# A change to a kernel

A Trainium2 kernel in raw Bass. Each change is traced through the code before it is run; then its result is given, and at the end why.

## The inputs

From the reference program:

~~~python
kernel_name = 'mk_flamingo_gated_d1_seqx_r4_e969a6'
~~~

The reference program's inputs, by name, type and shape:

~~~text
x: float32 [4, 512, 256]
ctx_1024: float32 [4, 512, 256]
g_xattn: float32 [1]
g_ffn: float32 [1]
L0_xattn_igate_w: float32 [8, 768]
L0_xattn_igate_b: float32 [8]
L0_xattn_fgate_w: float32 [8, 768]
L0_xattn_fgate_b: float32 [8]
L0_xattn_ln_scale: float32 [256]
L0_ffn_gate_w: float32 [8, 256]
L0_ffn_lb_bias: float32 [8]
L0_ffn_w1: float32 [8, 256, 256]
L0_ffn_w2: float32 [8, 256, 256]
L0_ffn_cfc: float32 [256, 256]
L0_ffn_cproj: float32 [256, 256]
~~~

## The kernel

This version passes the check below. Parts that the changes do not touch are left out, as marked.

~~~python
from contextlib import ExitStack
import numpy as np
import concourse.bass as bass
from concourse import mybir
F32 = mybir.dt.float32
I32 = mybir.dt.int32
U32 = mybir.dt.uint32
BF16 = mybir.dt.bfloat16
ALU = mybir.AluOpType
ACT = mybir.ActivationFunctionType
AX = mybir.AxisListType
P = 128
B, S, D = 4, 512, 256
NH, DH = 8, 32
C = S // P
KC = D // P
NBH = B * NH
HG = NH // 4
DV = DH + 1
GV = 4 * DV
E = 8
NE = E + 1
PS = 4
LAG = 2
MIXED = 3
T = B * S
UNIT = 256
HALF = UNIT // P
BLOCKS = T // UNIT + 1
REGION = BLOCKS * UNIT
NU = (2 * T + E * (UNIT - 1)) // UNIT
ROW = 2 * D
CHUNKS = B * C
SEG = CHUNKS * E
XB, YB, HB, GB = 4, 6, 4, 8
DONE = [(2 * P * (t + 1) - E) // UNIT + E for t in range(CHUNKS)]
ADD_LAG, EARLY = 15, 8
RUN = UNIT * E // P
LN_EPS, EPS, W_EPS = 1e-5, 1e-6, 1e-6
SCALE = float(DH) ** -0.5
NEG = -1e30
LOWEST = -3.0e38
HIGHEST = 3.0e38
LEAST = -2.0 ** -126
def gated_block(nc, x, ctx, ctxT, experts, gate_w, gate_b, row, route_w, parts, xs, ys, out):
    es = ExitStack()
    with es:
        def sb(name, shape, dt=F32):
            return es.enter_context(nc.sbuf_tensor(name, shape, dt))
        def sem(name):
            return es.enter_context(nc.semaphore(name))
# ... lines 52 to 61 left out
        def xT_part(b, t):
            return xT_parts[:, (0, 2, 1, 3)[b], t]
# ... lines 64 to 70 left out
        def img(b):
            return img01[:, b] if b < 2 else (img2, img3)[b - 2]
        def row_words(b):
            return img(b).rearrange("p c d -> p (c d)").bitcast(F32).rearrange("p (c d) -> p c d", c=C)
# ... lines 75 to 200 left out
        LOGITS, PLACES, COUNTS, SUMS = 0, 64, 128, (C - 1) * GV
        bank = [es.enter_context(nc.psum_tensor(f"bank{i}", [P, 512], F32)) for i in range(8)]
        l_x = [sem(f"l_x{b}") for b in range(B)]
        l_kT = [sem(f"l_kT{b}") for b in range(B)]
        l_ctx = [sem(f"l_ctx{b}") for b in range(B)]
        l_w = [sem(f"l_w{i}") for i in range(3)]
        l_gate, l_bias, l_consts = sem("l_gate"), sem("l_bias"), sem("l_consts")
# ... lines 208 to 227 left out
        local_ok, masked_ok, carry_ok, state_ok, inter_ok, scaled_ok, comb_ok = (
            sem(n) for n in ("local_ok", "masked_ok", "carry_ok", "state_ok", "inter_ok", "scaled_ok", "comb_ok"))
        hn_ok, stA_ok, mvA_ok, rsA_ok, varA_ok, x1_ok = (
            sem(n) for n in ("hn_ok", "stA_ok", "mvA_ok", "rsA_ok", "varA_ok", "x1_ok"))
        stB_ok, mvB_ok, rsB_ok, xn_ok = (sem(n) for n in ("stB_ok", "mvB_ok", "rsB_ok", "xn_ok"))
        w_hi_ok, w_ok = sem("w_hi_ok"), sem("w_ok")
# ... lines 234 to 254 left out
        def _(sp):
            def load_x(b):
                sp.dma_start(x_all[:, b], x[b].rearrange("(c p) d -> p c d", p=P)).then_inc(l_x[b], 16)
            def load_kT(b):
                sp.dma_start(kT_stage[:, b], ctxT[b].rearrange("(k p) s -> p k s", p=P)).then_inc(l_kT[b], 16)
            def load_expert(b, i):
                sp.dma_start(w_stage[:, i], experts[:, 3 * (b - 1) + i]).then_inc(l_w[i], 16)
# ... lines 262 to 270 left out
            for b in range(B):
                for c in range(C):
                    sp.dma_start(vaug[:, b, c, :, 0:DH], ctx[b, c * P:(c + 1) * P, :].rearrange("p (h d) -> p h d", h=NH))\
                        .then_inc(l_ctx[b], 16)
            for i in range(3):
                load_expert(1, i)
            def pad_group(b, hg):
                for h in range(4):
                    r = h * DH
                    sp.dma_start(q_pad[r:r + DH, :, hg * 4 + h, :], qT2[r:r + DH, :, b, hg, :]).then_inc(l_pad[hg], 16)
# ... lines 281 to 301 left out
            def next_expert(b, i):
                sp.wait_ge(w_ok, 3 * (b - 1) + i + 1)
                load_expert(b + 1, i)
# ... lines 305 to 329 left out
            def store(t):
                sp.wait_ge(y_ok, t + 1)
                sp.dma_start(out[t // C, t % C * P:(t % C + 1) * P], x_all[:, t // C, t % C]).then_inc(stored, 16)
            def first_row_of(u):
                return sp.value_load(row_tab[u:u + 1, 0:1], min_val=0, max_val=E * REGION)
# ... lines 335 to 349 left out
        def _(gp):
# ... lines 351 to 366 left out
            def rsqrt_x(b):
                gp.wait_ge(mv1_ok, b + 1)
                rsqrt(mv1[:, b], rs1[:, b], nb1[:, b], var1_ok, neg1_ok, b + 1, rs1_ok)
# ... lines 370 to 388 left out
            def k_low(b):
                gp.wait_ge(k_hi_ok, 1)
                g.tensor_tensor(kT2[:, 1, b].rearrange("p k s -> p (k s)"), kT_stage[:, b].rearrange("p k s -> p (k s)"),
                                kT2[:, 0, b].rearrange("p k s -> p (k s)"), ALU.subtract).then_inc(k_lo_ok[b], 1)
# ... lines 393 to 413 left out
            g.tensor_tensor(rows[0:32].rearrange("p (c s) -> p c s", c=C),
                            am[:, 0].rearrange("p (c s) -> p c s", c=C),
                            am[:, 1].rearrange("p (c s) -> p c s", c=C)[:, :, P - 1:P].to_broadcast([NBH, C, P]),
                            ALU.add).then_inc(state_row_ok, 1)
            def weigh_keys(b):
                if b >= 2:
                    gp.wait_ge(local_ok, (b - 1) * HG)
                g.tensor_tensor(k_wt[:, b % 2].rearrange("p c (h d) -> p c h d", h=NH),
                                vaug[:, b, 0:C - 1, :, 0:DH],
                                ex[:, 0:C - 1, bass.ds(b * NH, NH)].unsqueeze(3).to_broadcast([P, C - 1, NH, DH]),
                                ALU.mult).then_inc(k_wt_ok, 1)
            norms = [B]
            def attention_root(t):
                gp.wait_ge(mvA_ok, t + 1)
                g.tensor_tensor(mv2[:, 0, :, 1], mv2[:, 0, :, 1], eps_c[:], ALU.add).then_inc(varA_ok, 1)
                gp.wait_ge(varA_ok, t + 1)
                g.tensor_tensor(rs2[:, 0], mv2[:, 0, :, 1], neg_half[:], ALU.pow).then_inc(rsA_ok, 1)
            def expert_norm(t):
                norms[0] += 1
                if t > 0:
                    gp.wait_ge(xn_ok, t)
                    gp.wait_ge(chosen_ok, t)
                gp.wait_ge(mvB_ok, t + 1)
                rsqrt(mv2[:, 1], rs2[:, 1], nb2[:, 1], var1_ok, neg1_ok, norms[0], rsB_ok)
            def row_low(b):
                gp.wait_ge(row_hi_ok, b + 1)
                g.tensor_tensor(img(b)[:, :, D:2 * D], xn_b[b][:], img(b)[:, :, 0:D], ALU.subtract).then_inc(row_ok, 1)
            def send(b, k, c):
                g.indirect_dma_start(
                    out=xs, out_offset=bass.IndirectOffsetOnAxis(ap=slot[:, b, k, c:c + 1].bitcast(U32), axis=0),
                    in_=row_words(b)[:, c, :], in_offset=None).then_inc(sent, 16)
            def send_rows(b, k):
                if k == 0:
                    gp.wait_ge(slot_ok, b + 1)
                    gp.wait_ge(row_hi_ok, b + 1)
                    gp.wait_ge(row_ok, b + 1)
                for c in range(C):
                    send(b, k, c)
            def low_part(b, i):
                e = 3 * (b - 1) + i
                gp.wait_ge(w_hi_ok, e + 1)
                g.tensor_tensor(w_lo[:, e].rearrange("p a k d -> p (a k d)"),
                                w_stage[:, i].rearrange("p a k d -> p (a k d)"),
                                w_hi[:, e].rearrange("p a k d -> p (a k d)"), ALU.subtract).then_inc(w_ok, 1)
            gp.wait_ge(ex_ok, 1)
            gp.wait_ge(l_ctx[0], 16 * C)
            weigh_keys(0)
            g.memset(ones_b[:], 1.0).then_inc(g_step, 1)
            g.memset(least[:], LEAST).then_inc(g_step, 1)
            g.memset(fill_sel[:], 1.0).then_inc(g_step, 1)
            gp.wait_ge(g_step, 14)
            g.affine_select(out=fill_sel[:], in_=fill_sel[:], compare_op=ALU.is_ge, fill=0.0, base=0,
                            pattern=[[-P // E, E]], channel_multiplier=1).then_inc(g_step, 1)
            gp.wait_ge(g_step, 15)
            g.affine_select(out=fill_sel[:], in_=fill_sel[:], compare_op=ALU.is_ge, fill=0.0, base=P // E - 1,
                            pattern=[[P // E, E]], channel_multiplier=-1)
            g.affine_select(out=ltri[:], in_=ones_b[:], compare_op=ALU.is_gt, fill=0.0, base=0,
                            pattern=[[1, P]], channel_multiplier=-1)
            g.affine_select(out=least[:], in_=least[:], compare_op=ALU.is_gt, fill=0.0, base=0,
                            pattern=[[1, E], [-1, E]], channel_multiplier=0)
            g.iota(first_row_i[:], [[REGION, E]], base=0, channel_multiplier=0)
            g.iota(first_block_i[:], [[BLOCKS, E]], base=0, channel_multiplier=0)
            g.iota(unit_no_i[:], [[0, 1]], base=0, channel_multiplier=1)
            g.iota(fill_step_i[:], [[0, 1]], base=0, channel_multiplier=RUN)
            g.iota(run_row_i[:], [[UNIT, E]], base=0, channel_multiplier=0)
            g.iota(unit_row_i[:], [[1, NU]], base=0, channel_multiplier=0)
            g.memset(n_units[:, 0], 0.0)
            g.memset(zeros_s[:], 0.0)
            g.memset(origin[:, SEG:SEG + 1], 2.0 * E * BLOCKS)
            g.memset(turn[:], 1.0).then_inc(g_step, 1)
            gp.wait_ge(g_step, 16)
            g.tensor_copy(first_row[:], first_row_i[:])
            g.tensor_copy(fill_step[:], fill_step_i[:])
            g.tensor_copy(run_row[:], run_row_i[:])
            g.tensor_copy(first_block[:], first_block_i[:])
            g.tensor_copy(unit_no[:], unit_no_i[:])
            g.tensor_copy(unit_row[:], unit_row_i[:])
            g.memset(turn[:].rearrange("p (t e) -> p t e", e=E)[:, :, E - 1:E], 1.0 - E).then_inc(g_step, 1)
            gp.wait_ge(g_step, 17)
            g.memset(turn[:, SEG - 1:SEG], 0.0).then_inc(route_const, 1)
            gp.wait_ge(gain_ok, 1)
            gp.wait_ge(am3_ok, 1)
            gp.wait_ge(mid_ok, 1)
            low_part(1, 0)
            gp.wait_ge(l_ctx[1], 16 * C)
            weigh_keys(1)
            low_part(1, 1)
            low_part(1, 2)
            for i in range(3):
                low_part(2, i)
            attention_root(0)
            for i in range(3):
                low_part(3, i)
            gp.wait_ge(x1_ok, 2)
            gp.wait_ge(l_ctx[2], 16 * C)
            weigh_keys(2)
            expert_norm(0)
            attention_root(1)
            gp.wait_ge(x1_ok, 4)
            row_low(0)
            gp.wait_ge(l_ctx[3], 16 * C)
            weigh_keys(3)
            expert_norm(1)
            send_rows(0, 0)
            attention_root(2)
            send_rows(0, 1)
            gp.wait_ge(x1_ok, 6)
            row_low(1)
            expert_norm(2)
            for b in range(1, B):
                send_rows(b, 0)
                if b == B - 1:
                    gp.wait_ge(fill_row_ok, 1)
                    g.indirect_dma_start(
                        out=xs, out_offset=bass.IndirectOffsetOnAxis(ap=fill_row[:].bitcast(U32), axis=0),
                        in_=qT2[:].rearrange("p t b k s -> p (t b k s)").bitcast(F32), in_offset=None).then_inc(sent, 16)
                send_rows(b, 1)
            gp.wait_ge(slot_y_ok, 1)
            for t in range(CHUNKS):
                for i in range(YB):
                    gp.wait_ge(y_out[i], 16 * len(range(i, DONE[t], YB)))
                if t >= GB:
                    gp.wait_ge(y_ok, t - GB + 1)
                for k in range(2):
                    g.indirect_dma_start(
                        out=y_tok[:, t % GB, k, :], out_offset=None, in_=ys[0:DONE[t] * UNIT],
                        in_offset=bass.IndirectOffsetOnAxis(ap=slot_y[:, t // C, k, t % C:t % C + 1].bitcast(U32), axis=0))\
                        .then_inc(gathered[t % GB], 16)
        @block.tensor
        def _(pe):
            mm = nc.tensor.matmul
            def transpose_q(b):
                if b >= 2:
                    pe.wait_ge(q_lo_ok, KC * (b - 1))
                pe.wait_ge(q_ok, b + 1)
                for k in range(KC):
                    for c in range(C):
                        last = nc.tensor.transpose(bank[2 + 2 * (b % 2) + k][:, c * P:(c + 1) * P],
                                                   q_tok[:, b % 2, c, k * P:(k + 1) * P], ident[:])
                    last.then_inc(qT_psum, 1)
            def gates(b, half, data):
                for k in range(KC):
                    for part in range(2):
                        last = mm(bank[0][:], gate_pad[:, b, half + k].rearrange("p t m -> p (t m)"), data[:, part, b, k, :],
                                  start=(b == 0 and half == KC and k + part == 0),
                                  stop=(b == B - 1 and half == 0 and k + part == KC))
                return last
            def gates_q(b):
                pe.wait_ge(q_lo_ok, KC * (b + 1))
                return gates(b, 0, qT2)
            def gates_ctx(b):
                pe.wait_ge(k_lo_ok[b], 1)
                gates(b, KC, kT2)
            def keep_busy(to, n):
                for _ in range(n):
                    mm(to[:], ident_b[:], mask[:].rearrange("p c s -> p (c s)"), start=True, stop=True)
            pe.wait_ge(ident_ok, 1)
            transpose_q(0)
            pe.wait_ge(pad_ok, 1)
            gates_ctx(0)
            for b in range(1, B):
                transpose_q(b)
                if b < B - 1:
                    gates_ctx(b)
                if b == B - 2:
                    gates_ctx(B - 1)
                gates_q(b - 1)
            gates_q(B - 1).then_inc(gates_ok, 1)
            def head_scores(b, j):
                n = b * NH + j
                free = not isinstance(b, int) or n >= 2
                if free:
                    pe.wait_ge(exp_ok, n - 1)
                pick = pick3[:, bass.ds(n, 1)].to_broadcast([96, P])
                mm(bank[j % 2][:], pick, am3[:, 1, :], start=True, stop=False)
                for c in range(C):
                    mm(bank[j % 2][:, c * P:(c + 1) * P], am3[:, 0, c * P:(c + 1) * P], pick,
                       start=False, stop=False)
                mm(bank[j % 2][:], ident_b[:], mask[:].rearrange("p c s -> p (c s)"),
                   start=False, stop=True).then_inc(d_ok, 1)
                if j % 4 == 0:
                    pe.wait_ge(l_pad[j // 4], 64 + 96 * b)
                if free:
                    pe.wait_ge(p_ok, n - 1)
                for c in range(C):
                    at = slice(c * P, (c + 1) * P)
                    if b > 0:
# ... lines 601 to 607 left out
            def head_values(b, j):
                n = b * NH + j
                pe.wait_ge(p_ok, n + 1)
                if j % 4 == 0 and (not isinstance(b, int) or n > 0):
                    pe.wait_ge(comb_ok, b * HG + j // 4)
                for c in range(C):
                    at = (c % 2) * UNIT + (j % 4) * DV
                    last = mm(bank[4 + c // 2][:, at:at + 4 * DV].rearrange("p (r d) -> p r d", r=4), p_sb[:, j % PS, c * P:(c + 1) * P],
                              vaug[:, b, c, j:j + 1, :].to_broadcast([P, 4, DV]), start=True, stop=True)
                last.then_inc(pv_ok, 1)
            def group_state(b, hg):
                if hg == 0:
                    pe.wait_ge(k_wt_ok, b + 1)
                if isinstance(b, int) and b + hg == 0:
                    pe.wait_ge(decay_ok, 1)
                    pe.wait_ge(ones_v_ok, 1)
                    pe.wait_ge(l_ctx[0], 16 * C)
                    pe.wait_ge(l_bias, 32)
                    for k in range(KC):
# ... lines 627 to 644 left out
            def transpose_x(b, to):
                pe.wait_ge(x1_ok, 2 * (b + 1))
                if b >= 1:
                    pe.wait_ge(xT_f_ok, KC * b)
                for k in range(KC):
                    for c in range(C):
                        last = nc.tensor.transpose(bank[to[k]][:, c * P:(c + 1) * P], x_all[:, b, c, k * P:(k + 1) * P], ident[:])
                    last.then_inc(xT_psum, 1)
            def router(b):
                pe.wait_ge(xT_f_ok, KC * (b + 1))
                for c in range(C):
                    for k in range(KC):
                        last = mm(bank[6 if b == 2 else 7][:, LOGITS + c * E:LOGITS + (c + 1) * E], xT_b[b][:, k, c * P:(c + 1) * P], route_c[:, k, :],
                                  start=(k == 0), stop=(k == KC - 1))
                last.then_inc(logit_psum, 1)
            def places(b):
                to = bank[6 if b == 2 else 7]
                pe.wait_ge(chosen_ok, b + 1)
                flat = chosen[:].rearrange("p c e -> p (c e)")
                mm(to[:, PLACES:PLACES + C * E], ltri[:], flat, start=True, stop=False)
                for c in range(C - 1):
                    n = C - 1 - c
                    mm(to[:, PLACES + (c + 1) * E:PLACES + C * E].rearrange("p (c e) -> p c e", c=n), ones_b[:],
                       chosen[:, c:c + 1, :].to_broadcast([P, n, E]), start=False, stop=(c == C - 2))
                for c in range(C):
                    n = C - c
                    last = mm(to[:, COUNTS + c * E:COUNTS + C * E].rearrange("p (c e) -> p c e", c=n), ones_b[:],
                              chosen[:, c:c + 1, :].to_broadcast([P, n, E]), start=(c == 0), stop=(c == C - 1))
                last.then_inc(pos_psum, 1)
            def batch(b, first):
                for j in range(NH):
                    head_scores(b, j)
                    if b >= 2 and j == 3:
                        pe.wait_ge(centred_ok, 1)
                        router(b - 2)
                    if j % 4 == 0:
                        if b == 3 and j == 0:
                            pe.wait_ge(pos_free, 1)
                        if b >= 2 and j == 4:
                            pe.wait_ge(logit_ok, b - 1)
                        group_state(b, j // 4)
                    if j >= LAG:
                        head_values(b, j - LAG)
                    elif not first:
                        head_values(b - 1, NH + j - LAG)
                    if b >= 2 and j == 1:
                        pe.wait_ge(masked_ok, HG * b + 1)
                        pe.wait_ge(scaled_ok, HG * b)
                        transpose_x(b - 2, (7, 6))
                    if b >= 2 and j == 7:
                        pe.wait_ge(route_const, 1)
                        pe.wait_ge(masked_ok, HG * b + 2)
# ... lines 697 to 700 left out
            pe.wait_ge(a_ok, 1)
            keep_busy(bank[1], 10)
            pe.wait_ge(rows_ok, 1)
            pe.wait_ge(state_row_ok, 1)
            for c in range(C):
                last = nc.tensor.transpose(bank[5][:, c * 96:(c + 1) * 96], rows[:, c * P:(c + 1) * P],
                                           ident[0:96, 0:96])
            last.then_inc(rows_psum, 1)
            keep_busy(bank[1], 8)
            pe.wait_ge(decay_wide_ok, 1)
            pe.wait_ge(sel_ok, 2)
            mm(bank[7][:, 0:4 * B], head_rows[:],
               decay_wide[:].rearrange("r n t -> r (n t)"), start=True, stop=True).then_inc(decay_psum, 1)
            pe.wait_ge(const_ok, 3)
            pe.wait_ge(am3_ok, 1)
            pe.wait_ge(mid_ok, 1)
            pe.wait_ge(am_hi_ok, 2)
            batch(0, True)
            for b in range(1, B):
                pe.wait_ge(l_ctx[b], 16 * C)
            for b in range(1, B):
                batch(b, False)
            def up(b):
                if b == 0:
                    pe.wait_ge(w_ok, 1)
                    pe.wait_ge(exp_ok, B * NH)
                if b == 1:
                    pe.wait_ge(comb_ok, HG * B)
                if b == 2:
                    pe.wait_ge(xT_f_ok, KC * B)
                if b == 3:
                    pe.wait_ge(pos_free, B)
                pe.wait_ge(turned[b], 16 * C)
                for h in range(KC):
                    for k in range(KC):
                        for m, (w, part) in enumerate(((w_hi, 0), (w_hi, 1), (w_lo, 0))):
                            last = mm(bank[shared_banks[b][h]][:], w[:, 0, 0, k, h * P:(h + 1) * P], xT_part(b, part)[:, k, :],
                                      start=(k == 0 and m == 0), stop=(k == KC - 1 and m == MIXED - 1))
                    last.then_inc(up_ok, 1)
            def down(b):
                pe.wait_ge(hi_ok, KC * (b + 1))
                pe.wait_ge(lo_ok, KC * (b + 1))
                for c in range(C):
                    for h in range(KC):
                        for m, (s, w) in enumerate(((sq_hi, w_hi), (sq_hi, w_lo), (sq_lo, w_hi))):
                            at = (c % 2) * D
                            last = mm(bank[shared_banks[b][c // 2]][:, at:at + D],
                                      s[:, b % 2, h, c * P:(c + 1) * P], w[:, 0, 1, h, :],
                                      start=(h == 0 and m == 0), stop=(h == KC - 1 and m == MIXED - 1))
                last.then_inc(down_ok, 1)
            def unit_up(u, e):
                pe.wait_ge(l_unit[u % XB], 16 * (u // XB + 1))
                if u >= 2:
                    pe.wait_ge(u_relu, u - 1)
                for h in range(KC):
                    for k in range(KC):
                        for m, (w, part) in enumerate(((w_hi, 0), (w_hi, 1), (w_lo, 0))):
                            last = mm(bank[u % 2][:, h * UNIT:(h + 1) * UNIT], w[:, e, 0, k, h * P:(h + 1) * P],
                                      xu[:, u % XB, part, k, :],
                                      start=(k == 0 and m == 0), stop=(k == KC - 1 and m == MIXED - 1))
                last.then_inc(u_up, 1)
            def unit_down(u, e):
                pe.wait_ge(u_sq_hi, u + 1)
                pe.wait_ge(u_sq_lo, u + 1)
                if u >= 2:
                    pe.wait_ge(u_y, u - 1)
                for j in range(HALF):
                    for h in range(KC):
                        for m, (s, w) in enumerate(((unit_hi, w_hi), (unit_hi, w_lo), (unit_lo, w_hi))):
                            last = mm(bank[4 + u % 2][:, j * D:(j + 1) * D],
                                      s[:, u % HB, h, j * P:(j + 1) * P], w[:, e, 1, h, :],
                                      start=(h == 0 and m == 0), stop=(h == KC - 1 and m == MIXED - 1))
                last.then_inc(u_down, 1)
            head_values(B - 1, NH - 2)
            head_values(B - 1, NH - 1)
            pe.wait_ge(p_ok, B * NH)
            transpose_x(2, (2, 3))
            up(0)
            pe.wait_ge(scaled_ok, HG * B)
            pe.wait_ge(pos_free, 2)
            router(2)
            up(1)
            places(2)
            transpose_x(3, (2, 3))
            pe.wait_ge(pos_free, 2)
            router(3)
            down(0)
            places(3)
            up(2)
            down(1)
            up(3)
            down(2)
            down(3)
            pe.wait_ge(acc_ok, 2)
            pe.wait_ge(w_ok, NE)
            pe.wait_ge(xT_f_ok, B * KC)
            pe.wait_ge(pos_free, B)
            pe.wait_ge(table_ok, 1)
            of = [pe.value_load(expert_tab[u:u + 1, 0:1], min_val=1, max_val=E) for u in range(2)]
            unit_up(0, of[0])
            for u in range(1, NU + 1):
                if u + 1 < NU:
                    of.append(pe.value_load(expert_tab[u + 1:u + 2, 0:1], min_val=1, max_val=E))
                if u < NU:
                    unit_up(u, of[u])
                if u >= 2:
                    unit_down(u - 2, of[u - 2])
                if u == 2:
                    pe.wait_ge(table_ok, 2)
                    pe.wait_ge(acc_ok, 3)
                    mm(bank[2][:, 0:NU], turn[0:NU, 0:1].to_broadcast([NU, P]), unit_diag[:], start=True, stop=True)\
                        .then_inc(blocks_psum, 1)
            unit_down(NU - 1, of[NU - 1])
        @block.scalar
        def _(act):
            s = nc.scalar
            act.wait_ge(l_consts, 16)
            s.activation(tanhs[:], consts[:, D + E:D + E + 2], ACT.Tanh).then_inc(tanh_ok, 1)
            s.preload_act_table_set("natural_log_exp_and_others")
            def normalise(to, data, rs, nb, done, chunks=range(C)):
                for c in chunks:
                    last = s.activation(to[:, c, :], data[:, c, :], ACT.Identity, bias=nb[:, c:c + 1], scale=rs[:, c:c + 1])
                if done is not None:
                    last.then_inc(done, 1)
            def normalise_x(b):
                act.wait_ge(rs1_ok, b + 1)
                if b >= 2:
                    act.wait_ge(qT_psum, KC * (b - 1))
                normalise(q_tok[:, b % 2], x_all[:, b], rs1[:, b], nb1[:, b], q_ok)
            def high_k(b):
                act.wait_ge(l_kT[b], 16)
                s.activation(kT2[:, 0, b].rearrange("p k s -> p (k s)"), kT_stage[:, b].rearrange("p k s -> p (k s)"),
                             ACT.Copy).then_inc(k_hi_ok, 1)
            normalise_x(0)
            for b in range(B):
                if b == 0:
                    high_k(1)
                if b + 1 < B:
                    normalise_x(b + 1)
                for k in range(KC):
                    act.wait_ge(qT_psum, KC * b + k + 1)
                    s.activation(qT2[:, 0, b, k, :], bank[2 + 2 * (b % 2) + k][:], ACT.Copy).then_inc(q_hi_ok, 1)
            act.wait_ge(gates_ok, 1)
            for gate in (1, 0):
                at = 2 * NBH + gate * NBH
                s.activation(lo_rows[:, gate], bank[0][at:at + NBH, :], ACT.Copy).then_inc(gate_lo_ok, 1)
            act.wait_ge(f_abs_ok, 1)
            s.activation(f_abs, f_abs, ACT.Exp, scale=-1.0).then_inc(f_exp_ok, 1)
            act.wait_ge(f_exp_ok, 1)
            s.activation(f_abs, f_abs, ACT.Ln, bias=1.0).then_inc(f_log_ok, 1)
            act.wait_ge(a_ok, 1)
            s.activation(am3[0:32, 0], am[:, 0], ACT.Copy).then_inc(am_hi_ok, 1)
            act.wait_ge(m_ok, 1)
            s.activation(am[:, 1], f_pre, ACT.Copy, scale=-1.0).then_inc(neg_m_ok, 1)
            act.wait_ge(neg_m_ok, 1)
            s.activation(am3[0:32, 1], am[:, 1], ACT.Copy).then_inc(am_hi_ok, 1)
            act.wait_ge(am_rest_ok, 1)
            act.wait_ge(r1_ok, 1)
            s.activation(am3[32:64], am_rest, ACT.Copy).then_inc(mid_ok, 1)
            act.wait_ge(decay_row_ok, 1)
            s.activation(decay_exp[:], decay_row[:], ACT.Exp).then_inc(decay_exp_ok, 1)
            act.wait_ge(rows_psum, 1)
            s.activation(ex[:].rearrange("p c r -> p (c r)"), bank[5][:, 0:C * 96], ACT.Exp).then_inc(ex_ok, 1)
            act.wait_ge(decay_psum, 1)
            s.activation(decay[:].rearrange("p n t -> p (n t)"), bank[7][:, 0:4 * B], ACT.Copy).then_inc(decay_ok, 1)
            def head_exp(b, j):
                n = b * NH + j
                act.wait_ge(d_ok, n + 1)
                if not isinstance(b, int) or n >= 2:
                    act.wait_ge(p_ok, n - 1)
                s.activation(d_sb[:, j % 2, :], bank[j % 2][:], ACT.Exp).then_inc(exp_ok, 1)
            def high_part(b, i):
                e = 3 * (b - 1) + i
                act.wait_ge(l_w[i], 16 * b)
                s.activation(w_hi[:, e].rearrange("p a k d -> p (a k d)"),
                             w_stage[:, i].rearrange("p a k d -> p (a k d)"), ACT.Copy).then_inc(w_hi_ok, 1)
            def state_blocks(b, hg):
                n = b * HG + hg
                act.wait_ge(local_ok, n + 1)
                if n == 0:
                    act.wait_ge(centred_ok, 1)
                if b > 0:
                    act.wait_ge(state_lo_ok, n - 1)
                for h in range(4):
                    r = h * DH
                    last = s.activation(state[r:r + DH, hg, :, h * DV:(h + 1) * DV],
                                        bank[7][r:r + DH, 0:(C - 1) * GV].rearrange("p (c g) -> p c g", c=C - 1)[:, :, h * DV:(h + 1) * DV],
                                        ACT.Copy, scale=SCALE)
                last.then_inc(masked_ok, 1)
            def state_high(b, hg):
                n = b * HG + hg
                act.wait_ge(state_ok, n + 1)
                if not isinstance(b, int) or b > 0:
                    act.wait_ge(inter_ok, n - 1)
                s.activation(state2[:, 0, hg], state[:, hg], ACT.Copy).then_inc(state_hi_ok, 1)
            def normaliseB(t, half):
                if half == 0:
                    act.wait_ge(rsB_ok, t + 1)
                    if 0 < t < 3:
                        act.wait_ge(row_ok, t)
                    if t == 3:
                        act.wait_ge(p_ok, B * NH)
                normalise(xn_b[t], x_all[:, t], rs2[:, 1], nb2[:, 1], xn_ok if half else None, (2 * half, 2 * half + 1))
            def row_high(b):
                act.wait_ge(xn_ok, b + 1)
                if b == 2:
                    act.wait_ge(qk_ok, B * NH)
                if b == 3:
                    act.wait_ge(w_ok, NE)
                s.activation(img(b)[:, :, 0:D], xn_b[b][:], ACT.Copy).then_inc(row_hi_ok, 1)
            def copy_x(b, frm):
                for k in range(KC):
                    act.wait_ge(xT_psum, KC * b + k + 1)
                    if 0 < b < 3:
                        act.wait_ge(logit_psum, b)
                    if b == 3:
                        act.wait_ge(pv_ok, B * NH)
                    s.activation(xT_b[b][:, k, :], bank[frm[k]][:], ACT.Copy).then_inc(xT_f_ok, 1)
            def probabilities():
                act.wait_ge(logit_ok, B)
                s.activation(probs[:].rearrange("p b c e -> p (b c e)"), logits[:].rearrange("p b c e -> p (b c e)"),
                             ACT.Exp, scale=-1.0).then_inc(probs_ok, 1)
            def batch(b):
                for j in range(NH):
                    head_exp(b, j)
                    if j % 4 == 0:
                        state_blocks(b, j // 4)
                    if j % 4 == 1:
                        state_high(b, j // 4)
                    if b == 0 and j < 3:
                        high_part(1, j)
                    if b == 0 and j >= 5:
                        high_part(2, j - 5)
                    if b == 1 and j in (3, 6, 7):
                        high_part(3, (3, 6, 7).index(j))
                    if b >= 2:
                        if j == 1:
                            copy_x(b - 2, (7, 6))
                        if j in (2, 3):
                            normaliseB(b - 2, j - 2)
                        if j == 5:
                            row_high(b - 2)
            act.wait_ge(const_ok, 3)
            for b in range(B):
                batch(b)
            def relu(b):
                if b == 0:
                    act.wait_ge(pv_ok, B * NH)
                for h in range(KC):
                    act.wait_ge(up_ok, KC * b + h + 1)
                    if b >= 1:
                        act.wait_ge(sq_ok, KC * (b - 1) + h + 1)
                        act.wait_ge(hi_ok, KC * (b - 1) + h + 1)
                    s.activation(relu_z[:, h, :], bank[shared_banks[b][h]][:], ACT.Relu).then_inc(relu_ok, 1)
            def square(b):
                for h in range(KC):
                    act.wait_ge(relu_ok, KC * b + h + 1)
                    if b >= 1:
                        act.wait_ge(lo_ok, KC * (b - 1) + h + 1)
                    s.activation(sq[:, h, :], relu_z[:, h, :], ACT.Square).then_inc(sq_ok, 1)
            def square_high(b):
                for h in range(KC):
                    act.wait_ge(relu_ok, KC * b + h + 1)
                    if b >= 2:
                        act.wait_ge(down_ok, b - 1)
                    s.activation(sq_hi[:, b % 2, h, :], relu_z[:, h, :], ACT.Square).then_inc(hi_ok, 1)
            def first_root(i, n, mv_ok, t):
                act.wait_ge(mv_ok, t + 1)
                s.activation(root[:, n - 1, 0], mv2[:, i, :, 1], ACT.Ln, bias=eps_c[:, 0:1]).then_inc(ln_ok, 1)
                act.wait_ge(ln_ok, n)
                s.activation(root[:, n - 1, 0], root[:, n - 1, 0], ACT.Exp, scale=-0.5).then_inc(root_ok, 1)
            copy_x(2, (2, 3))
            first_root(0, 1, mvA_ok, B - 1)
            normaliseB(2, 0)
            normaliseB(2, 1)
            row_high(2)
            relu(0)
            square(0)
            square_high(0)
            copy_x(3, (2, 3))
            first_root(1, 2, mvB_ok, B - 1)
            normaliseB(3, 0)
            normaliseB(3, 1)
            row_high(3)
            relu(1)
            square(1)
            square_high(1)
            probabilities()
            for b in range(2, B):
                relu(b)
                square(b)
                square_high(b)
            def unit_high(u):
                act.wait_ge(u_up, u + 1)
                if u >= 2:
                    act.wait_ge(u_sq, u - 1)
                s.activation(unit_z[:, u % 2], bank[u % 2][:], ACT.Relu).then_inc(u_relu, 1)
                act.wait_ge(u_relu, u + 1)
                if u >= HB:
                    act.wait_ge(u_down, u - HB + 1)
                s.activation(unit_hi[:, u % HB].rearrange("p h s -> p (h s)"), unit_z[:, u % 2], ACT.Square).then_inc(u_sq_hi, 1)
            def unit_y(u):
                act.wait_ge(u_down, u + 1)
                if u >= YB:
                    act.wait_ge(y_out[u % YB], 16 * (u // YB))
                s.activation(y_sb[:, u % YB].rearrange("p j d -> p (j d)"), bank[4 + u % 2][:], ACT.Copy).then_inc(u_y, 1)
            def store_y(u):
                act.wait_ge(u_y, u + 1)
                s.dma_start(ys[u * UNIT:(u + 1) * UNIT].rearrange("(p j) d -> p j d", p=P), y_sb[:, u % YB]).then_inc(y_out[u % YB], 16)
            act.wait_ge(lo_ok, B * KC)
            unit_high(0)
            for u in range(1, NU + 1):
# ... lines 1013 to 1022 left out
        def _(dve):
            v = nc.vector
            steps = [0]
            def step(ins):
                steps[0] += 1
                ins.then_inc(v_step, 1)
                dve.wait_ge(v_step, steps[0])
# ... lines 1030 to 1037 left out
            def low_q(b):
                for k in range(KC):
                    dve.wait_ge(q_hi_ok, KC * b + k + 1)
                    v.tensor_tensor(qT2[:, 1, b, k, :], bank[2 + 2 * (b % 2) + k][:], qT2[:, 0, b, k, :],
                                    ALU.subtract).then_inc(q_lo_ok, 1)
# ... lines 1043 to 1112 left out
            def centre_route():
                dve.wait_ge(local_ok, 1)
                v.scalar_tensor_tensor(route_c[:], bank[7][:, SUMS:SUMS + E].unsqueeze(1).to_broadcast([P, KC, E]),
                                       -1.0 / D, route[:], ALU.mult, ALU.add).then_inc(centred_ok, 1)
# ... lines 1117 to 1124 left out
            def state_low(b, hg):
                n = b * HG + hg
                dve.wait_ge(state_hi_ok, n + 1)
                v.tensor_tensor(state2[:, 1, hg], state[:, hg], state2[:, 0, hg], ALU.subtract).then_inc(state_lo_ok, 1)
# ... lines 1129 to 1149 left out
            def norm_divide(t):
                if t > 0:
                    dve.wait_ge(x1_ok, 2 * t)
                step(v.reciprocal(norm[:, 2], norm[:, 1]))
                v.tensor_tensor(h_n[:].rearrange("p c (h d) -> p (c h) d", h=NH),
# ... lines 1155 to 1157 left out
            def statsA(t):
                dve.wait_ge(hn_ok, t + 1)
                for c in range(C):
                    last = v.bn_stats(st2[:, 0, c, :], h_n[:, c, :])
                last.then_inc(stA_ok, 1)
            def meanA(t):
                for c in range(C):
                    last = v.bn_aggr(mv2[:, 0, c, :], st2[:, 0, c, :])
                last.then_inc(mvA_ok, 1)
            def statsB(t, half):
                dve.wait_ge(x1_ok, 2 * (t + 1))
                for c in (2 * half, 2 * half + 1):
                    last = v.bn_stats(st2[:, 1, c, :], x_all[:, t, c, :])
                last.then_inc(stB_ok, 1)
# ... lines 1172 to 1177 left out
            def row_low(b):
                dve.wait_ge(row_hi_ok, b + 1)
                v.tensor_tensor(img(b)[:, :, D:2 * D], xn_b[b][:], img(b)[:, :, 0:D], ALU.subtract).then_inc(row_ok, 1)
            def read_logits(b):
                dve.wait_ge(logit_psum, b + 1)
                dve.wait_ge(rsB_ok, b + 1)
                raw = bank[6 if b == 2 else 7][:, LOGITS:LOGITS + C * E].rearrange("p (c e) -> p c e", c=C)
                v.tensor_tensor(logits[:, b], raw, rs2[:, 1].unsqueeze(2).to_broadcast([P, C, E]), ALU.mult).then_inc(logit_ok, 1)
            def choose(b):
                dve.wait_ge(logit_ok, b + 1)
                step(v.tensor_tensor(biased[:], logits[:, b], consts[:, D:D + E].unsqueeze(1).to_broadcast([P, C, E]), ALU.add))
                step(v.tensor_tensor(lead[:].rearrange("p t (j i) -> p t j i", j=E),
                                     biased[:].unsqueeze(2).to_broadcast([P, C, E, E]),
                                     biased[:].unsqueeze(3).to_broadcast([P, C, E, E]), ALU.subtract))
                step(v.tensor_tensor(lead[:], lead[:], least[:].rearrange("p j i -> p (j i)")
                                     .unsqueeze(1).to_broadcast([P, C, E * E]), ALU.is_gt))
                step(v.tensor_reduce(rank[:], lead[:].rearrange("p t (j i) -> p t j i", j=E), AX.X, ALU.add))
                if b >= 1:
                    dve.wait_ge(pos_psum, b)
                v.tensor_scalar(chosen[:], rank[:], 1.5, None, ALU.is_lt).then_inc(chosen_ok, 1)
                v.tensor_scalar(onehot[:, b, 0], rank[:], 0.0, None, ALU.is_equal)
                step(v.tensor_scalar(onehot[:, b, 1], rank[:], 1.0, None, ALU.is_equal))
            def place(b):
                at = bank[6 if b == 2 else 7]
                base = first_row[:] if b == 0 else cum[:, b - 1, C - 1, :]
                base = base.unsqueeze(1).to_broadcast([P, C, E])
                if b == 0:
                    dve.wait_ge(route_const, 1)
                dve.wait_ge(pos_psum, b + 1)
                step(v.tensor_tensor(pos[:], at[:, PLACES:PLACES + C * E].rearrange("p (c e) -> p c e", c=C), base, ALU.add))
                v.tensor_tensor(cum[:, b], at[:, COUNTS:COUNTS + C * E].rearrange("p (c e) -> p c e", c=C), base, ALU.add)\
                    .then_inc(pos_free, 1)
                step(v.tensor_tensor(picked[:], onehot[:, b], pos[:].unsqueeze(1).to_broadcast([P, 2, C, E]), ALU.mult))
                step(v.tensor_reduce(pos[:, 0:2, 0:C], picked[:], AX.X, ALU.add))
                v.tensor_copy(slot[:, b], pos[:, 0:2, 0:C]).then_inc(slot_ok, 1)
            def fill_rows():
                dve.wait_ge(pos_free, B)
                step(v.tensor_tensor(fill_at[:], cum[:, B - 1, C - 1, :], run_row[:], ALU.subtract))
                step(v.tensor_tensor(fill_at[:], fill_at[:], fill_sel[:], ALU.mult))
                step(v.tensor_reduce(fill_sum[:], fill_at[:], AX.X, ALU.add))
                v.tensor_tensor(fill_row[:], fill_sum[:], fill_step[:], ALU.add).then_inc(fill_row_ok, 1)
# ... lines 1219 to 1232 left out
            def tables():
                dve.wait_ge(pos_free, B)
                step(v.scalar_tensor_tensor(units_up[:].rearrange("p t e -> p (t e)").rearrange("p (t e) -> p t e", e=E),
                                            cum[:].rearrange("p b c e -> p (b c) e"), float(UNIT - 1),
                                            first_row[:].unsqueeze(1).to_broadcast([P, CHUNKS, E]), ALU.add, ALU.subtract))
                step(v.tensor_scalar(units_up[:], units_up[:], UNIT.bit_length() - 1, None, ALU.logical_shift_right))
                step(v.tensor_copy(n_units[:, 1:], units_up[:]))
                length = jump
                step(v.tensor_tensor(length[:].rearrange("p (t e) -> p t e", e=E), n_units[:, 1:], n_units[:, 0:CHUNKS], ALU.subtract))
                step(v.tensor_tensor_scan(unit_end[:], length[:], zeros_s[:], 0.0, ALU.add, ALU.add))
                step(v.tensor_tensor(origin[:, 0:SEG].rearrange("p (t e) -> p t e", e=E), n_units[:, 0:CHUNKS],
                                     first_block[:].unsqueeze(1).to_broadcast([P, CHUNKS, E]), ALU.add))
                step(v.tensor_tensor(origin[:, 1:SEG], origin[:, 1:SEG], unit_end[:, 0:SEG - 1], ALU.subtract))
                step(v.tensor_tensor(jump[:], origin[:, 1:SEG + 1], origin[:, 0:SEG], ALU.subtract))
                step(v.tensor_scalar(passed[:], unit_end[:], unit_no[:], None, ALU.is_le))
                step(v.tensor_tensor(unit_end[:], passed[:], turn[:], ALU.mult))
                step(v.tensor_reduce(n_passed[:], unit_end[:], AX.X, ALU.add))
                v.tensor_scalar(expert_tab[:], n_passed[:], 1.0, None, ALU.add)
                step(v.tensor_tensor(unit_end[:], passed[:], jump[:], ALU.mult))
                step(v.tensor_reduce(block_of[:], unit_end[:], AX.X, ALU.add))
                step(v.tensor_tensor(block_of[:], block_of[:], unit_no[:], ALU.add))
                v.tensor_scalar(row_tab[:], block_of[:], float(E * BLOCKS), float(UNIT), ALU.min, ALU.mult).then_inc(table_ok, 1)
                v.tensor_scalar(unit_diag[:], ident[0:NU, 0:NU], block_of[0:NU], None, ALU.mult).then_inc(table_ok, 1)
# ... lines 1256 to 1271 left out
            def gained_rows(t):
                dve.wait_ge(mvA_ok, t + 1)
                for c in range(C):
                    last = v.scalar_tensor_tensor(h_n[:, c], h_n[:, c], mv2[:, 0, c, 0:1], ln_gain[:], ALU.subtract, ALU.mult)
                step(last)
            def residual(t):
                if t < B - 1:
                    dve.wait_ge(rsA_ok, t + 1)
                for c in range(C):
                    last = v.scalar_tensor_tensor(x_all[:, t, c], h_n[:, c], rs2[:, 0, c:c + 1], x_all[:, t, c], ALU.mult, ALU.add)
                    if c % 2 == 1:
                        last.then_inc(x1_ok, 1)
            def batch(b):
                for j in range(NH):
                    head_product(b, j)
                    if j == 0:
# ... lines 1288 to 1291 left out
                        group_states(b, 0)
                    if j == 1 and b >= 1:
                        group_add(b - 1, 1)
                        norm_sum(b - 1)
                    if j == 2:
                        state_low(b, 0)
                        if b >= 1:
                            norm_divide(b - 1)
                    if j == 3 and b >= 1:
                        statsA(b - 1)
                        dve.wait_ge(stA_ok, b)
# ... lines 1303 to 1313 left out
                            choose(b - 2)
                    if j == 6:
                        state_low(b, 1)
                        if b >= 1:
                            residual(b - 1)
                    if j == 7 and b >= 1:
                        if b >= 2:
                            place(b - 2)
                        statsB(b - 1, 0)
                        statsB(b - 1, 1)
                        dve.wait_ge(stB_ok, 2 * b)
                        meanB(b - 1)
            step(v.memset(carried[:, 0], 0.0))
            dve.wait_ge(decay_ok, 1)
            dve.wait_ge(const_ok, 3)
            dve.wait_ge(ex_ok, 1)
            for b in range(B):
                batch(b)
            def inverse_root(i, n, mv_ok, t):
                at = root[:, n - 1]
                dve.wait_ge(mv_ok, t + 1)
                step(v.tensor_scalar(at[:, 1], mv2[:, i, :, 1], LN_EPS, None, ALU.add))
                dve.wait_ge(root_ok, n)
                step(v.tensor_tensor(at[:, 2], at[:, 0], at[:, 0], ALU.mult))
                step(v.scalar_tensor_tensor(at[:, 2], at[:, 2], -0.5, at[:, 1], ALU.mult, ALU.mult))
                step(v.scalar_tensor_tensor(rs2[:, i], at[:, 2], 1.5, at[:, 0], ALU.add, ALU.mult))
            def norm_rows(t):
                statsB(t, 0)
                statsB(t, 1)
                dve.wait_ge(stB_ok, 2 * (t + 1))
                meanB(t)
            def square_low(b):
                for h in range(KC):
                    dve.wait_ge(sq_ok, KC * b + h + 1)
                    dve.wait_ge(hi_ok, KC * b + h + 1)
                    if b >= 2:
                        dve.wait_ge(down_ok, b - 1)
                    v.tensor_tensor(sq_lo[:, b % 2, h, :], sq[:, h, :], sq_hi[:, b % 2, h, :],
                                    ALU.subtract).then_inc(lo_ok, 1)
            def accumulate(b):
                dve.wait_ge(down_ok, b + 1)
                for c in range(C):
                    at = (c % 2) * D
                    last = v.scalar_tensor_tensor(x_all[:, b, c, :], bank[shared_banks[b][c // 2]][:, at:at + D],
                                                  tanhs[:, 1:2], x_all[:, b, c, :], ALU.mult, ALU.add)
                last.then_inc(acc_ok, 1)
            def unit_square(u):
                dve.wait_ge(u_relu, u + 1)
                if u >= 2:
                    dve.wait_ge(u_sq_lo, u - 1)
                v.tensor_tensor(unit_sq[:, u % 2], unit_z[:, u % 2], unit_z[:, u % 2], ALU.mult).then_inc(u_sq, 1)
            def unit_low(u):
                dve.wait_ge(u_sq, u + 1)
                dve.wait_ge(u_sq_hi, u + 1)
                if u >= HB:
                    dve.wait_ge(u_down, u - HB + 1)
                v.tensor_tensor(unit_lo[:, u % HB].rearrange("p h s -> p (h s)"), unit_sq[:, u % 2],
                                unit_hi[:, u % HB].rearrange("p h s -> p (h s)"), ALU.subtract).then_inc(u_sq_lo, 1)
            def combine(t):
                b, c = t // C, t % C
                dve.wait_ge(gathered[t % GB], 32 * (t // GB + 1))
                step(v.scalar_tensor_tensor(x_all[:, b, c], y_tok[:, t % GB, 0], weight[:, 0, b, c:c + 1], x_all[:, b, c],
                                            ALU.mult, ALU.add))
                v.scalar_tensor_tensor(x_all[:, b, c], y_tok[:, t % GB, 1], weight[:, 1, b, c:c + 1], x_all[:, b, c],
                                       ALU.mult, ALU.add).then_inc(y_ok, 1)
            group_scale(B - 1, 1)
            group_add(B - 1, 1)
            norm_sum(B - 1)
            norm_divide(B - 1)
            statsA(B - 1)
            dve.wait_ge(stA_ok, B)
            meanA(B - 1)
            gained_rows(B - 1)
            read_logits(2)
            choose(2)
            inverse_root(0, 1, mvA_ok, B - 1)
            residual(B - 1)
            norm_rows(B - 1)
            row_low(2)
            place(2)
            inverse_root(1, 2, mvB_ok, B - 1)
            v.scalar_tensor_tensor(nb2[:, 1], mv2[:, 1, :, 0], -1.0, rs2[:, 1], ALU.mult, ALU.mult).then_inc(rsB_ok, 1)
            square_low(0)
            read_logits(3)
            choose(3)
            row_low(3)
            place(3)
            fill_rows()
            square_low(1)
            tables()
            square_low(2)
            accumulate(0)
            accumulate(1)
            square_low(3)
            accumulate(2)
            accumulate(3)
            unit_square(0)
            for u in range(1, NU + 1):
                unit_low(u - 1)
                if u < NU:
                    unit_square(u)
                if u == 3:
                    pick()
                if u == 4:
                    weigh()
                if u == 6:
                    match_blocks()
                if u == 7:
                    return_rows()
                if u >= ADD_LAG:
                    combine(u - ADD_LAG)
            for t in range(NU + 1 - ADD_LAG, CHUNKS):
                combine(t)
def kernel(x, ctx_1024, g_xattn, g_ffn, L0_xattn_igate_w, L0_xattn_igate_b, L0_xattn_fgate_w, L0_xattn_fgate_b,
           L0_xattn_ln_scale, L0_ffn_gate_w, L0_ffn_lb_bias, L0_ffn_w1, L0_ffn_w2, L0_ffn_cfc, L0_ffn_cproj):
    import concourse.bacc as bacc
    from concourse.bass_utils import run_bass_kernel_spmd
    a = np.asarray
    def halves(w):
        return a(w).transpose(2, 0, 1).reshape(KC, P, -1, w.shape[1]).transpose(1, 2, 0, 3)
    up = np.concatenate([halves(a(L0_ffn_cfc)[None]), halves(a(L0_ffn_w1))], 1)
    down = np.concatenate([halves(a(L0_ffn_cproj)[None]), halves(a(L0_ffn_w2))], 1)
    gates = np.concatenate([a(L0_xattn_igate_w), a(L0_xattn_fgate_w)], 0)
    arrays = {
        "x": a(x),
        "ctx": a(ctx_1024),
        "ctxT": a(ctx_1024).transpose(0, 2, 1),
        "experts": np.stack([up, down], 2),
        "gate_w": gates.T.reshape(3 * KC, P, 2 * NH).transpose(1, 0, 2),
        "gate_b": np.stack([np.tile(a(L0_xattn_igate_b), B), np.tile(a(L0_xattn_fgate_b), B)], 1),
        "row": np.concatenate([a(L0_xattn_ln_scale), a(L0_ffn_lb_bias), a(g_xattn), a(g_ffn)])[None],
        "route_w": a(L0_ffn_gate_w).T.reshape(KC, P, E).transpose(1, 0, 2),
    }
    arrays = {n: np.ascontiguousarray(v) for n, v in arrays.items()}
    nc = bacc.Bacc("TRN2", target_bir_lowering=False, num_devices=1)
    args = {n: nc.dram_tensor(n, v.shape, F32, kind="ExternalInput").ap() for n, v in arrays.items()}
    out = nc.dram_tensor("out", (B, S, D), F32, kind="ExternalOutput").ap()
    xs = nc.dram_tensor("xs", (E * REGION + UNIT, D), F32).ap()
    ys = nc.dram_tensor("ys", (NU * UNIT, D), F32).ap()
    parts = nc.dram_tensor("parts", (B - 1, 2, 2, P, KC * S), BF16).ap()
    gated_block(nc, parts=parts, xs=xs, ys=ys, out=out, **args)
    r = run_bass_kernel_spmd(nc, [arrays], core_ids=[0])
    return r.results[0]["out"]
~~~

## The check

Each version is built for the chip and then run in the instruction-level simulator with its race detector on. The run must end, and the outputs must be finite and agree with the reference within bounds. A version can fail by a data race, a semaphore race, a deadlock, NaN or inf, wrong values, a read of memory that it has not written, or a refusal by the build. The simulator fills memory that was never written with NaN and refuses most reads of bytes that still belong to an earlier tile. The race detector takes semaphore waits and drains, with what follows from them, as order. Queue order serves between TensorE's matmuls and transposes, except in the row-tile case below; on another engine it does not order a compute instruction's write after an earlier compute instruction's read, whatever the distance. It also counts as data races, when nothing orders them, two engines on one PSUM bank and 32-partition quadrant, reads included; two matmuls from different row tiles of one tiling mode into one bank and quadrant; and two Pool instructions in which different Q7 cores both read or both write the same 16 partitions, the cores being counted from each operand's start partition. A wait on an engine's compute instruction covers its earlier compute instructions. Most reads of SBUF or PSUM bytes last written under another tensor's name are refused, padding included.

## Change 1, to the kernel above

~~~diff
--- before.py
+++ after.py
@@ -501,26 +501,29 @@
             low_part(1, 2)
             for i in range(3):
                 low_part(2, i)
+            low_part(3, 0)
+            low_part(3, 1)
             attention_root(0)
-            for i in range(3):
-                low_part(3, i)
-            gp.wait_ge(x1_ok, 2)
             gp.wait_ge(l_ctx[2], 16 * C)
             weigh_keys(2)
+            gp.wait_ge(x1_ok, 2)
+            low_part(3, 2)
+            gp.wait_ge(l_ctx[3], 16 * C)
+            weigh_keys(3)
             expert_norm(0)
             attention_root(1)
             gp.wait_ge(x1_ok, 4)
             row_low(0)
-            gp.wait_ge(l_ctx[3], 16 * C)
-            weigh_keys(3)
             expert_norm(1)
             send_rows(0, 0)
             attention_root(2)
             send_rows(0, 1)
             gp.wait_ge(x1_ok, 6)
             row_low(1)
+            send_rows(1, 0)
             expert_norm(2)
-            for b in range(1, B):
+            send_rows(1, 1)
+            for b in range(2, B):
                 send_rows(b, 0)
                 if b == B - 1:
                     gp.wait_ge(fill_row_ok, 1)
@@ -775,10 +778,10 @@
             head_values(B - 1, NH - 1)
             pe.wait_ge(p_ok, B * NH)
             transpose_x(2, (2, 3))
-            up(0)
             pe.wait_ge(scaled_ok, HG * B)
             pe.wait_ge(pos_free, 2)
             router(2)
+            up(0)
             up(1)
             places(2)
             transpose_x(3, (2, 3))
@@ -931,8 +934,8 @@
                         high_part(1, j)
                     if b == 0 and j >= 5:
                         high_part(2, j - 5)
-                    if b == 1 and j in (3, 6, 7):
-                        high_part(3, (3, 6, 7).index(j))
+                    if b == 1 and j in (2, 3, 5):
+                        high_part(3, (2, 3, 5).index(j))
                     if b >= 2:
                         if j == 1:
                             copy_x(b - 2, (7, 6))
@@ -1388,17 +1391,17 @@
             choose(2)
             inverse_root(0, 1, mvA_ok, B - 1)
             residual(B - 1)
-            norm_rows(B - 1)
             row_low(2)
             place(2)
+            norm_rows(B - 1)
             inverse_root(1, 2, mvB_ok, B - 1)
             v.scalar_tensor_tensor(nb2[:, 1], mv2[:, 1, :, 0], -1.0, rs2[:, 1], ALU.mult, ALU.mult).then_inc(rsB_ok, 1)
-            square_low(0)
             read_logits(3)
             choose(3)
             row_low(3)
             place(3)
             fill_rows()
+            square_low(0)
             square_low(1)
             tables()
             square_low(2)
~~~

### Trace

1. The diff, hunk by hunk.
- Hunk 1 (Pool): `low_part(3, 0)` and `low_part(3, 1)` move before `attention_root(0)`. `weigh_keys(2)` moves before the `x1_ok` 2 wait, and `weigh_keys(3)` before `expert_norm(0)`. `send_rows(1, 0)` moves before `expert_norm(2)`, and the loop starts at b=2. Touched: `w_lo`, `w_stage`, `k_wt`, `xs`; `w_hi_ok`, `w_ok`, `local_ok`, `k_wt_ok`, `slot_ok`, `row_ok`, `rsB_ok`.
- Hunk 2 (PE): `up(0)` moves after `router(2)`. Touched: bank 6, `shared_banks[0]`, `up_ok`, `logit_psum`.
- Hunk 3 (ACT): `high_part(3, i)` runs at j = 2, 3, 5 of batch 1 instead of 3, 6, 7. Touched: `l_w`, `w_hi`, `w_hi_ok`.
- Hunk 4 (DVE): `norm_rows(3)` moves after `place(2)`, and `square_low(0)` moves after `fill_rows()`. Touched: `st2`, `mv2[:, 1]`, `sq_lo`; `lo_ok`, `mvB_ok`, `pos_psum`.

2. Expert weights, hunks 1 and 3. Can Pool block ACT's batch 1? With `e = 3 * (b - 1) + i`, the b=3 parts are e = 6, 7, 8.
- `low_part(3, 0)` waits `w_hi_ok` 7, raised by ACT at b=1, j=2. `low_part(3, 1)` waits 8, raised at j=3.
- `high_part(3, i)` waits `l_w[i]` 48, the third load of `w_stage[:, i]`. `next_expert(2, i)` issues that load after `w_ok` reaches 4+i, which `low_part(2, i)` raises earlier on Pool.
- `attention_root(0)` follows and waits `mvA_ok` 1. Its `rsA_ok` is needed by `residual(0)` at DVE b=1, j=6, later than ACT's j=3.
- `low_part(3, 2)` stands behind `x1_ok` 2 and waits `w_hi_ok` 9 from ACT j=5, which takes nothing from Pool past `low_part(2, 2)`.

The printed waits form no cycle. The places where SP calls `next_expert` are left out.

3. `weigh_keys` moved earlier. Is a `k_wt` slot overwritten while PE reads it? `weigh_keys(2)` writes slot 0 behind `gp.wait_ge(local_ok, (b - 1) * HG)` = 2, the two groups of batch 0. `weigh_keys(3)` writes slot 1 behind `local_ok` 4, the groups of batch 1, which needed only `k_wt_ok` 2. Both keep their `l_ctx` wait of 64. The increment of `local_ok` in `group_state` and the allocation of `k_wt` are left out. As printed, the wait travels with the call.

4. `send_rows(1, 0)` before `expert_norm(2)`. Does `slot_ok` 2 depend on `rsB_ok` 3? `place(1)` runs at DVE batch 3, j=7, and waits `pos_psum` 2. `read_logits(1)` waits `rsB_ok` only for 2, from `expert_norm(1)`. `expert_norm(2)` waits `mvB_ok` 3 from `meanB(2)`, which follows `place(1)` on DVE in any case. `row_ok` 2 comes from `row_low(1)` just above. The sends stay at 4 batches × 2 × 4 plus the fill, so the total on `sent` is unchanged.

5. Hunk 2. `router(2)` writes bank 6 behind `scaled_ok` 8, `pos_free` 2 and `xT_f_ok` 6. ACT's `copy_x(2, (2, 3))` raises `xT_f_ok` to 6 and is the first call after its batches, needing `xT_psum` 5 and 6 from `transpose_x(2, (2, 3))`. It needs nothing from `up(0)`. `up(0)` carries its own waits (`w_ok` 1, `exp_ok` 32, `turned[0]` 64) and now runs behind more waits than before. The values of `shared_banks` are left out. The swap drops no wait.

6. `norm_rows(3)` moved later. `statsB(3, ·)` waits `x1_ok` 8 from `residual(3)`, still earlier on DVE. `meanB(3)` rewrites `mv2[:, 1]`, last read by Pool's `expert_norm(2)`; `read_logits(2)` has already waited `rsB_ok` 3. `inverse_root(1, 2, …)` rewrites `rs2[:, 1]`, read by ACT's `normaliseB(2, ·)`; `row_low(2)` waited `row_hi_ok` 3, raised after `act.wait_ge(xn_ok, b + 1)`.

`place(2)` waits `pos_psum` 3 from `places(2)`. That sits behind `up(1)` (`comb_ok` 8, `turned[1]`) and `chosen_ok` 3 from `choose(2)`, and no printed wait there names `mvB_ok` 4. ACT's `first_root(1, 2, mvB_ok, 3)` simply waits longer.

7. `square_low(0)` moved after `fill_rows()`. Who waits on `lo_ok`, and what now precedes its first increment? The only printed increment is in `square_low`: `.then_inc(lo_ok, 1)`, once per h, KC = 2 per call. So `lo_ok` is 0 until `square_low(0)` and 2 after it.

PE's tail, which the diff leaves alone at this place, reads:
`router(3)`, `down(0)`, `places(3)`.

DVE's tail now reads:
`read_logits(3)`, `choose(3)`, `row_low(3)`, `place(3)`, `fill_rows()`, `square_low(0)`.

Run by hand:
- PE runs `router(3)` once `copy_x(3)` gives `xT_f_ok` 8; `logit_psum` becomes 4.
- PE enters `down(0)`. `pe.wait_ge(hi_ok, KC * (b + 1))` = 2 is met by `square_high(0)`. `pe.wait_ge(lo_ok, KC * (b + 1))` = 2 finds 0, and PE stops there.
- DVE runs `read_logits(3)` (`logit_psum` 4, `rsB_ok` 4), then `choose(3)` (`pos_psum` 3, raising `chosen_ok` to 4), then `row_low(3)` (`row_hi_ok` 4 from `row_high(3)`, which precedes `relu(1)` on ACT).
- DVE enters `place(3)`: `dve.wait_ge(pos_psum, b + 1)` = 4. `places(b)` raises `pos_psum` once per call, so after b = 0, 1, 2 it stands at 3.
- The fourth increment is `last.then_inc(pos_psum, 1)` in `places(3)`, which lies behind the wait in `down(0)` in PE's stream.

PE needs `square_low(0)`, which lies behind `place(3)`; `place(3)` needs `places(3)`, which lies behind `down(0)`. In the passing order `square_low(0)` came before `read_logits(3)`, so `lo_ok` reached 2 first. The new order closes a cycle that no timing opens.

8. Can another engine break the cycle? ACT runs `relu(1)`, then `square(1)` waits `lo_ok` at `KC * (b - 1) + h + 1` = 1 and stops too. Pool waits `slot_ok` 4 in `send_rows(3, 0)`, raised at the end of `place(3)`. SP's `store` waits `y_ok`, raised only by `combine`. No printed line on these three engines raises `lo_ok` or `pos_psum`. The moved call itself writes `sq_lo[:, 0]` from `sq` and `sq_hi` behind `sq_ok` and `hi_ok`, with the same operands as before.

9. Weighing. Steps 2 to 6 found no race, no illegal operand and no new allocation in the printed lines; the riskiest early access, `weigh_keys(3)` on slot 1, is held by `local_ok` 4. Step 7 found a wait cycle that holds on every schedule: PE at `lo_ok` 2 in `down(0)` against DVE at `pos_psum` 4 in `place(3)`. A fault through aliasing in the omitted allocations could come earlier, but nothing printed shows one. The run is expected to stop in that cycle, with `out` never stored.

Verdict before the run: it deadlocks (chance of passing: 2 in 100).

### Result

The version deadlocked.

~~~text
DeadlockException: Deadlock detected!
simulate(): machine quiescent with 50 timeline(s) still parked — deadlock:
  core 0 I-193: parked on SemWait { wait: SyncWait { sync_type: semaphore, id: 207, ant_name: Some("table_ok"), wait_mode: sem_ge_imm, wait_value: Some(1), wait_reg: None }, receive_overhead_ns: 0 }
  core 0 I-2093: parked on SemWait { wait: SyncWait { sync_type: semaphore, id: 212, ant_name: Some("lo_ok"), wait_mode: sem_ge_imm, wait_value: Some(2), wait_reg: None }, receive_overhead_ns: 29 }
~~~

## Trying a fix

Step 7 found this fault. The message's second line, I-2093 parked on `lo_ok` for 2, is the wait in `down(0)`; the first, `table_ok` for 1, is a follower of the stalled DVE, since `tables()` raises it. The repair tried here raises `lo_ok` to 2 before `place(3)` waits.

~~~diff
--- before.py
+++ after.py
@@ -1400,7 +1400,7 @@
             choose(3)
             row_low(3)
+            square_low(0)
             place(3)
             fill_rows()
-            square_low(0)
             square_low(1)
             tables()
~~~

`square_low(0)` needs only `sq_ok` 2 and `hi_ok` 2, which ACT raises before `copy_x(3)`. It frees `down(0)`, and `places(3)` then raises `pos_psum` to 4 for `place(3)`. `down(1)` stands behind `places(3)`, so `square_low(1)` may stay late. `row_low(3)` needs `row_hi_ok` 4, which ACT gives ahead of `square(1)`. No count changes. The remaining risk is a race of the other moves through left-out aliases, which the deadlock may have hidden; it weighs little. Chance of passing: 88 in 100.

The patched version passed the check.

The pass confirms that the wait cycle is gone with every other move of the change kept; the hunks were not run one by one, and the patched version was not run on a chip. It cures the fault. It gives up only part of one move: `square_low(0)` still follows `row_low(3)`, but no longer `place(3)` and `fill_rows()`. Issuing `places(3)` before `down(0)` on PE would also open the cycle, so raising `lo_ok` before `place(3)` waits is not the only possible repair; that order was not run.

## Why change 1 failed

The rule comes from the code: each engine runs its stream in order, so a `wait_ge` holds everything behind it. Before the change, `square_low(0)` stood ahead of `read_logits(3)`, so its increments came before DVE needed anything that PE issues after `down(0)`. A chip would hang too: the Trainium skill's "Debugging Trainium Hangs" names unsatisfiable semaphore waits as a cause of hangs.

The trace in hindsight. Step 7 decided it. The message prints two of the 50 parked timelines and shows only PE's side of the cycle; DVE's wait on `pos_psum` follows from the code, and the patched run bears it out. The patched version passed, which settles step 9's doubt about an earlier fault through aliasing: none showed in the simulator. Steps 2, 3, 5 and 6 rested partly on left-out lines: SP's calls of `next_expert`, the increment of `local_ok`, `shared_banks`, and what raises `turned`. The patched version keeps the moves examined in steps 2 to 6, so their findings hold in the simulator for the moves together.

To carry over. When a call that increments a semaphore moves later in one engine's stream, list every wait it now stands behind. Check that none of them is fed, directly or through the waits of further engines, by an instruction that stands behind a wait for the moved increment.
